# Per-engine step order of the windowed-attention slot, rescheduled on the tensor, scalar and vector engines

A Trainium2 kernel in raw Bass, reviewed for correctness before it was run.

## The reference

~~~python
import numpy as np
import jax
import jax.numpy as jnp
def _softmax(x, axis=-1):
    return jax.nn.softmax(x, axis=axis)
def _gelu(x):
    return jax.nn.gelu(x, approximate=True)
def _silu(x):
    return jax.nn.silu(x)
def _sigmoid(x):
    return jax.nn.sigmoid(x)
def _layernorm(x, axis=-1, eps=1e-05):
    m = jnp.mean(x, axis=axis, keepdims=True)
    v = jnp.var(x, axis=axis, keepdims=True)
    return (x - m) / jnp.sqrt(v + eps)
def _scatter_add(tgt, idx, src, axis=0):
    return tgt.at[idx].add(src)
def _segment_sum(src, seg, n):
    return jax.ops.segment_sum(src, seg, n)
kernel_name = 'mk_adaln_d1_jaxref_r8_37ece9'
def setup_inputs(seed: int=0):
    np.random.seed(seed)
    _w = jnp.asarray
    def _L0_attn_setup():
        import jax, jax.numpy as jnp
        import numpy as np
        INFTY_APPROX = 1e+30
        ROTARY_BASE = 10000.0
        D_HEAD = 128
        def rope(x, base=ROTARY_BASE):
            *_, length, width = x.shape
            half = width // 2
            positions = jnp.arange(length)[:, None].astype(jnp.float32)
            ang_freqs = jnp.power(base, -jnp.arange(half) / half)[None, :]
            radians = positions * ang_freqs
            cos = jnp.cos(radians).astype(x.dtype)[None, None]
            sin = jnp.sin(radians).astype(x.dtype)[None, None]
            even, odd = jnp.split(x, 2, axis=-1)
            return jnp.concatenate([even * cos - odd * sin, even * sin + odd * cos], axis=-1)
        key = jax.random.key(seed)
        ks = jax.random.split(key, 5)
        B, T, M, H, D = (2, 256, 128, 8, D_HEAD)
        x = jax.random.normal(ks[0], (B, T, M), dtype=jnp.float32)
        scale = M ** (-0.5)
        wq = jax.random.normal(ks[1], (M, H, D), dtype=jnp.float32) * scale
        wk = jax.random.normal(ks[2], (M, H, D), dtype=jnp.float32) * scale
        wv = jax.random.normal(ks[3], (M, H, D), dtype=jnp.float32) * scale
        wo = jax.random.normal(ks[4], (H, D, M), dtype=jnp.float32) * scale
        return {'x': x, 'wq': wq, 'wk': wk, 'wv': wv, 'wo': wo}
    _L0_attn_in = _L0_attn_setup()
    def _L0_ffn_setup():
        import jax, jax.numpy as jnp
        import numpy as np
        DIM = 128
        DEPTH = 6
        HEADS = 16
        DIM_HEAD = 64
        WINDOW = 32
        INNER = HEADS * DIM_HEAD
        DIM_INNER = int(DIM * 4 * 2 / 3)
        QK_SCALE = 8.0
        def shift_tokens(t):
            a, s = jnp.split(t, 2, -1)
            s = jnp.pad(s, ((0, 0), (1, 0), (0, 0)))[:, :-1]
            return jnp.concatenate([a, s], -1)
        def l2norm(t):
            return t / jnp.maximum(jnp.linalg.norm(t, axis=-1, keepdims=True), 1e-12)
        def rotate_half(x):
            x1, x2 = jnp.split(x, 2, -1)
            return jnp.concatenate([-x2, x1], -1)
        def rotary_tables(n):
            half = jnp.arange(0, DIM_HEAD, 2, dtype=jnp.float32)
            inv_freq = 1.0 / 10000.0 ** (half / DIM_HEAD)
            t = jnp.arange(n, dtype=jnp.float32)
            freqs = t[:, None] * inv_freq[None, :]
            freqs = jnp.concatenate([freqs, freqs], -1)
            base_scale = (half + 0.4 * DIM_HEAD) / (1.4 * DIM_HEAD)
            power = (t - n // 2) / (WINDOW // 2)
            scale = base_scale[None, :] ** power[:, None]
            scale = jnp.concatenate([scale, scale], -1)
            return (freqs, scale)
        def local_attention(q, k, v):
            b, h, n, d = q.shape
            w = WINDOW
            nw = n // w
            bq = q.reshape(b, h, nw, w, d)
            bk = k.reshape(b, h, nw, w, d)
            bv = v.reshape(b, h, nw, w, d)
            def look(t):
                p = jnp.pad(t, ((0, 0), (0, 0), (1, 0), (0, 0), (0, 0)))
                return jnp.concatenate([p[:, :, :nw], p[:, :, 1:]], axis=3)
            bk2, bv2 = (look(bk), look(bv))
            seq = jnp.arange(n).reshape(nw, w)
            seq_p = jnp.pad(seq, ((1, 0), (0, 0)), constant_values=-1)
            jt = jnp.concatenate([seq_p[:nw], seq_p[1:]], axis=1)
            it = seq[:, :, None]
            jb = jt[:, None, :]
            mask = (it < jb) | (it > jb + w) | (jb == -1)
            sim = jnp.einsum('bhwie,bhwje->bhwij', bq, bk2) * QK_SCALE
            sim = jnp.where(mask, -jnp.finfo(sim.dtype).max, sim)
            attn = jax.nn.softmax(sim, -1)
            out = jnp.einsum('bhwij,bhwje->bhwie', attn, bv2)
            return out.reshape(b, h, n, d)
        def attn_layer(x, Wqkv, qs, ksc, Wo):
            b, n, _ = x.shape
            qkv = x @ Wqkv
            q, k, v = jnp.split(qkv, 3, -1)
            sh = lambda t: t.reshape(b, n, HEADS, DIM_HEAD).transpose(0, 2, 1, 3)
            q, k, v = (sh(q), sh(k), sh(v))
            q = l2norm(q) * qs
            k = l2norm(k) * ksc
            freqs, scale = rotary_tables(n)
            cos, sin = (jnp.cos(freqs), jnp.sin(freqs))
            q = q * cos * scale + rotate_half(q) * sin * scale
            inv = 1.0 / scale
            k = k * cos * inv + rotate_half(k) * sin * inv
            out = local_attention(q, k, v)
            out = out.transpose(0, 2, 1, 3).reshape(b, n, INNER)
            return out @ Wo
        def ffn_layer(x, g, bln, W1, b1, W2, b2):
            mu = x.mean(-1, keepdims=True)
            var = ((x - mu) ** 2).mean(-1, keepdims=True)
            xn = (x - mu) / jnp.sqrt(var + 1e-05) * g + bln
            hg = xn @ W1 + b1
            a, gate = jnp.split(hg, 2, -1)
            return a * jax.nn.gelu(gate, approximate=False) @ W2 + b2
        key = jax.random.key(seed)
        ks = jax.random.split(key, 8)
        B, N = (2, 256)
        init = lambda k, shape: jax.random.normal(k, shape, jnp.float32) * 0.02
        return {'x': jax.random.normal(ks[0], (B, N, DIM), jnp.float32), 'Wqkv': init(ks[1], (DEPTH, DIM, 3 * INNER)), 'q_scale': jnp.ones((DEPTH, DIM_HEAD), jnp.float32), 'k_scale': jnp.ones((DEPTH, DIM_HEAD), jnp.float32), 'Wo': init(ks[2], (DEPTH, INNER, DIM)), 'ln_g': jnp.ones((DEPTH, DIM), jnp.float32), 'ln_b': jnp.zeros((DEPTH, DIM), jnp.float32), 'W1': init(ks[3], (DEPTH, DIM, 2 * DIM_INNER)), 'b1': jnp.zeros((DEPTH, 2 * DIM_INNER), jnp.float32), 'W2': init(ks[4], (DEPTH, DIM_INNER, DIM)), 'b2': jnp.zeros((DEPTH, DIM), jnp.float32)}
    _L0_ffn_in = _L0_ffn_setup()
    _L0_c = _w((lambda *s: np.random.randn(*s).astype(np.float32) * 0.05)(8, 128))
    _L0_wmod = _w((lambda *s: np.random.randn(*s).astype(np.float32) * 0.05)(128, 6 * 128) * 128 ** (-0.5))
    _d = {'L0_attn_x': _L0_attn_in['x'], 'L0_attn_wq': _L0_attn_in['wq'], 'L0_attn_wk': _L0_attn_in['wk'], 'L0_attn_wv': _L0_attn_in['wv'], 'L0_attn_wo': _L0_attn_in['wo'], 'L0_ffn_Wqkv': _L0_ffn_in['Wqkv'], 'L0_ffn_q_scale': _L0_ffn_in['q_scale'], 'L0_ffn_k_scale': _L0_ffn_in['k_scale'], 'L0_ffn_Wo': _L0_ffn_in['Wo'], 'L0_ffn_ln_g': _L0_ffn_in['ln_g'], 'L0_ffn_ln_b': _L0_ffn_in['ln_b'], 'L0_ffn_W1': _L0_ffn_in['W1'], 'L0_ffn_b1': _L0_ffn_in['b1'], 'L0_ffn_W2': _L0_ffn_in['W2'], 'L0_ffn_b2': _L0_ffn_in['b2'], 'L0_c': _L0_c, 'L0_wmod': _L0_wmod}
    _x0 = _d['L0_attn_x']
    _d['L0_attn_x'] = jax.random.normal(jax.random.fold_in(jax.random.key(seed), 1), (8, 256, 128), dtype=_x0.dtype)
    del _x0
    return _d
def reference(L0_attn_x, L0_attn_wq, L0_attn_wk, L0_attn_wv, L0_attn_wo, L0_ffn_Wqkv, L0_ffn_q_scale, L0_ffn_k_scale, L0_ffn_Wo, L0_ffn_ln_g, L0_ffn_ln_b, L0_ffn_W1, L0_ffn_b1, L0_ffn_W2, L0_ffn_b2, L0_c, L0_wmod):
    def _L0_attn_ref(x, wq, wk, wv, wo):
        import jax, jax.numpy as jnp
        import numpy as np
        INFTY_APPROX = 1e+30
        ROTARY_BASE = 10000.0
        D_HEAD = 128
        def rope(x, base=ROTARY_BASE):
            *_, length, width = x.shape
            half = width // 2
            positions = jnp.arange(length)[:, None].astype(jnp.float32)
            ang_freqs = jnp.power(base, -jnp.arange(half) / half)[None, :]
            radians = positions * ang_freqs
            cos = jnp.cos(radians).astype(x.dtype)[None, None]
            sin = jnp.sin(radians).astype(x.dtype)[None, None]
            even, odd = jnp.split(x, 2, axis=-1)
            return jnp.concatenate([even * cos - odd * sin, even * sin + odd * cos], axis=-1)
        B, T, M = x.shape
        q = jnp.einsum('bim,mhd->bhid', x, wq)
        k = jnp.einsum('bim,mhd->bhid', x, wk)
        v = jnp.einsum('bim,mhd->bhid', x, wv)
        q = rope(q)
        k = rope(k)
        s = jnp.einsum('bhid,bhjd->bhij', q, k) / jnp.asarray(D_HEAD, q.dtype)
        i = jnp.arange(T)[:, None]
        j = jnp.arange(T)[None, :]
        mask = (i < j)[None, None]
        s = s - jnp.asarray(INFTY_APPROX, s.dtype) * mask
        p = jax.nn.softmax(s, axis=-1)
        o = jnp.einsum('bhij,bhjd->bhid', p, v)
        return jnp.einsum('bhid,hdm->bim', o, wo)
    def _L0_ffn_ref(x, Wqkv, q_scale, k_scale, Wo, ln_g, ln_b, W1, b1, W2, b2):
        import jax, jax.numpy as jnp
        import numpy as np
        DIM = 128
        DEPTH = 6
        HEADS = 16
        DIM_HEAD = 64
        WINDOW = 32
        INNER = HEADS * DIM_HEAD
        DIM_INNER = int(DIM * 4 * 2 / 3)
        QK_SCALE = 8.0
        def shift_tokens(t):
            a, s = jnp.split(t, 2, -1)
            s = jnp.pad(s, ((0, 0), (1, 0), (0, 0)))[:, :-1]
            return jnp.concatenate([a, s], -1)
        def l2norm(t):
            return t / jnp.maximum(jnp.linalg.norm(t, axis=-1, keepdims=True), 1e-12)
        def rotate_half(x):
            x1, x2 = jnp.split(x, 2, -1)
            return jnp.concatenate([-x2, x1], -1)
        def rotary_tables(n):
            half = jnp.arange(0, DIM_HEAD, 2, dtype=jnp.float32)
            inv_freq = 1.0 / 10000.0 ** (half / DIM_HEAD)
            t = jnp.arange(n, dtype=jnp.float32)
            freqs = t[:, None] * inv_freq[None, :]
            freqs = jnp.concatenate([freqs, freqs], -1)
            base_scale = (half + 0.4 * DIM_HEAD) / (1.4 * DIM_HEAD)
            power = (t - n // 2) / (WINDOW // 2)
            scale = base_scale[None, :] ** power[:, None]
            scale = jnp.concatenate([scale, scale], -1)
            return (freqs, scale)
        def local_attention(q, k, v):
            b, h, n, d = q.shape
            w = WINDOW
            nw = n // w
            bq = q.reshape(b, h, nw, w, d)
            bk = k.reshape(b, h, nw, w, d)
            bv = v.reshape(b, h, nw, w, d)
            def look(t):
                p = jnp.pad(t, ((0, 0), (0, 0), (1, 0), (0, 0), (0, 0)))
                return jnp.concatenate([p[:, :, :nw], p[:, :, 1:]], axis=3)
            bk2, bv2 = (look(bk), look(bv))
            seq = jnp.arange(n).reshape(nw, w)
            seq_p = jnp.pad(seq, ((1, 0), (0, 0)), constant_values=-1)
            jt = jnp.concatenate([seq_p[:nw], seq_p[1:]], axis=1)
            it = seq[:, :, None]
            jb = jt[:, None, :]
            mask = (it < jb) | (it > jb + w) | (jb == -1)
            sim = jnp.einsum('bhwie,bhwje->bhwij', bq, bk2) * QK_SCALE
            sim = jnp.where(mask, -jnp.finfo(sim.dtype).max, sim)
            attn = jax.nn.softmax(sim, -1)
            out = jnp.einsum('bhwij,bhwje->bhwie', attn, bv2)
            return out.reshape(b, h, n, d)
        def attn_layer(x, Wqkv, qs, ksc, Wo):
            b, n, _ = x.shape
            qkv = x @ Wqkv
            q, k, v = jnp.split(qkv, 3, -1)
            sh = lambda t: t.reshape(b, n, HEADS, DIM_HEAD).transpose(0, 2, 1, 3)
            q, k, v = (sh(q), sh(k), sh(v))
            q = l2norm(q) * qs
            k = l2norm(k) * ksc
            freqs, scale = rotary_tables(n)
            cos, sin = (jnp.cos(freqs), jnp.sin(freqs))
            q = q * cos * scale + rotate_half(q) * sin * scale
            inv = 1.0 / scale
            k = k * cos * inv + rotate_half(k) * sin * inv
            out = local_attention(q, k, v)
            out = out.transpose(0, 2, 1, 3).reshape(b, n, INNER)
            return out @ Wo
        def ffn_layer(x, g, bln, W1, b1, W2, b2):
            mu = x.mean(-1, keepdims=True)
            var = ((x - mu) ** 2).mean(-1, keepdims=True)
            xn = (x - mu) / jnp.sqrt(var + 1e-05) * g + bln
            hg = xn @ W1 + b1
            a, gate = jnp.split(hg, 2, -1)
            return a * jax.nn.gelu(gate, approximate=False) @ W2 + b2
        for i in range(DEPTH):
            x = attn_layer(shift_tokens(x), Wqkv[i], q_scale[i], k_scale[i], Wo[i]) + x
            x = ffn_layer(shift_tokens(x), ln_g[i], ln_b[i], W1[i], b1[i], W2[i], b2[i]) + x
        return x
    x = L0_attn_x
    mod = (_silu(L0_c) @ L0_wmod).reshape(L0_c.shape[0], 6, 1, -1)
    sa, ca, ga, sb, cb, gb = (mod[:, 0], mod[:, 1], mod[:, 2], mod[:, 3], mod[:, 4], mod[:, 5])
    ga = (2 * (ga >= 0) - 1) * jnp.maximum(jnp.abs(ga), 0.25)
    gb = (2 * (gb >= 0) - 1) * jnp.maximum(jnp.abs(gb), 0.25)
    h = _layernorm(x, axis=-1) * (1 + ca) + sa
    x = x + ga * _L0_attn_ref(h, L0_attn_wq, L0_attn_wk, L0_attn_wv, L0_attn_wo)
    h = _layernorm(x, axis=-1) * (1 + cb) + sb
    x = x + gb * _L0_ffn_ref(h, L0_ffn_Wqkv, L0_ffn_q_scale, L0_ffn_k_scale, L0_ffn_Wo, L0_ffn_ln_g, L0_ffn_ln_b, L0_ffn_W1, L0_ffn_b1, L0_ffn_W2, L0_ffn_b2)
    return x
_drawn_inputs = setup_inputs
def setup_inputs(seed=0):
    import zlib
    import numpy as np
    out = dict(_drawn_inputs(seed))
    spreads = {'L0_ffn_q_scale': (1.0, 0.6),
     'L0_ffn_k_scale': (1.0, 0.6),
     'L0_ffn_ln_g': (1.0, 0.6),
     'L0_ffn_ln_b': (0.0, 0.8),
     'L0_ffn_b1': (0.0, 0.8),
     'L0_ffn_b2': (0.0, 0.662)}
    factors = {'L0_attn_wq': 6.164, 'L0_attn_wk': 6.152, 'L0_ffn_W1': 7.452, 'L0_ffn_W2': 7.314}
    for name, (base, spread) in spreads.items():
        noise = np.random.default_rng([zlib.crc32(name.encode()), seed]).standard_normal(out[name].shape)
        drawn = base * np.exp(spread * noise) if base else spread * noise
        out[name] = jnp.asarray(drawn.astype(out[name].dtype))
    for name, factor in factors.items():
        out[name] = (out[name] * factor).astype(out[name].dtype)
    return out
~~~

## The kernel before

This version passed the check below.

Parts that the change does not touch are left out, as marked.

~~~python
from contextlib import ExitStack
import numpy as np
import concourse.bass as bass
from concourse import mybir
F32 = mybir.dt.float32
BF16 = mybir.dt.bfloat16
ACT = mybir.ActivationFunctionType
ALU = mybir.AluOpType
AX = mybir.AxisListType
P = 128
B, T, M = 8, 256, 128
NT = T // P
CH = 512
INNER = 1024
GROUPS = INNER // CH
DEPTH, HB, DB, WIN = 6, 16, 64, 32
NW = T // WIN
HA, DA = 8, 128
F = int(M * 4 * 2 / 3)
FCH = [min(P, F - n) for n in range(0, F, P)]
half = M // 2
FT = CH // P
FP = B * NT // FT
NEG = -1.0e30
QK = GROUPS * NT * 2
NCH = GROUPS * NT * 3
UNITS = 4
PAIRS = HB // 2
EPS = 1e-5
NEWTON = 3
I32 = mybir.dt.int32
FNORM = 4 + 3 * NEWTON
NORM = 4 + 3 * NEWTON
PERM = None
NAMES = {}
PERM_A = None
NAMES_A = {}
# ... lines 38 to 51 left out
def build(nc, x, wq, wk, wv, wo, Wqkv, q_scale, k_scale, Wo, ln_g, ln_b, W1, b1, W2, b2, c, wmod,
          eye_in, masks_in, ropeA_in, ropeB_in, out):
    with ExitStack() as ctx:
        def sb(name, shape, dt=F32):
            return ctx.enter_context(nc.sbuf_tensor(name, shape, dt))
        def ev(name, per, credit=0, step=1):
            e = Ev(ctx.enter_context(nc.semaphore(name)), per, credit, step)
# ... lines 59 to 139 left out
        def bank(name):
            return ctx.enter_context(nc.psum_tensor(name, [P, CH], F32))
# ... lines 142 to 483 left out
        def slot_a(en, e, it, b, g, F_, K_, L_, nxt=False):
            ib, gb_ = (it, g - 1) if g else (it - 1, GROUPS - 1)
            il, gl = it - 1, g
            c0, j0 = 6 * g, 4 * g
            jb, h0 = 4 * gb_, 4 * gb_
            hl = 4 * gl + 3
            steps = []
            F = lambda f, *a, on=True: steps.append((F_ and on, f, a))
            K = lambda f, *a, on=True: steps.append((K_ and on, f, a))
            L = lambda f, *a, on=True: steps.append((L_ and on, f, a))
            first, second = g == 0, g == 1
            if en == "pe":
                F(proj_a, it, c0)
                L(turn_p_a, il, hl)
                K(turn_a, ib, jb)
                F(proj_a, it, c0 + 1)
                K(turn_a, ib, jb + 1)
                L(values_a, il, hl, *((a_hc, it) if first and F_ else ()))
                K(turn_a, ib, jb + 2)
                F(proj_a, it, c0 + 2)
                K(turn_a, ib, jb + 3)
                L(out_a, il, on=second)
                K(scores_a, ib, h0)
                F(proj_a, it, c0 + 3)
                K(scores_a, ib, h0 + 1)
                L(modulation, il, (it, 3) if K_ else (il, 7), on=second)
                F(proj_a, it, c0 + 4)
                K(turn_p_a, ib, h0)
                K(scores_a, ib, h0 + 2)
                K(values_a, ib, h0, *((a_y, il, 0) if second and L_ else ()))
                K(turn_p_a, ib, h0 + 1)
                K(scores_a, ib, h0 + 3)
                F(proj_a, it, c0 + 5)
                K(values_a, ib, h0 + 1)
                K(turn_p_a, ib, h0 + 2)
                F(norm1_turn, it + 1, on=second and nxt)
                K(values_a, ib, h0 + 2)
            if en == "act":
# ... lines 522 to 525 left out
                K(turn_copy_a, ib, jb + 2)
                F(move_v_a, it, c0 + 2)
                K(turn_copy_a, ib, jb + 3)
                K(exponent_a, ib, h0)
# ... lines 530 to 535 left out
                K(exponent_a, ib, h0 + 3)
                F(move_v_a, it, c0 + 5)
                K(copy_p_a, ib, h0 + 2)
                K(copy_o_a, ib, h0 + 1)
                K(copy_o_a, ib, h0 + 2)
            if en == "dve":
                ln_on = nxt and first
                chain = norm1_chain(e, it + 1) if first else norm2_chain(e, il)
                link = lambda *a: next(chain, None)
                def links(n):
                    for _ in range(n):
                        F(link, on=first and nxt)
                        L(link, on=second)
                F(rotate_a, it, j0)
                F(norm1_stats, it + 1, b + 1, on=ln_on)
                F(rotate_a, it, j0 + 1)
                K(max_a, ib, h0)
                F(rotate_a, it, j0 + 2)
                K(max_a, ib, h0 + 1)
                L(gates, il, b - 1, on=second)
                K(soft_norm_a, ib, h0)
                L(residual_a, il, b - 1, on=second)
                links(1)
                K(soft_norm_a, ib, h0 + 1)
                links(2)
                K(max_a, ib, h0 + 2)
                links(3)
                F(rotate_a, it, j0 + 3)
                links(1)
                K(max_a, ib, h0 + 3)
                links(2)
                K(soft_norm_a, ib, h0 + 2)
                links(4)
                F(norm1, it + 1, b + 1, on=ln_on)
                L(norm2, il, b - 1, on=second)
                K(soft_norm_a, ib, h0 + 3)
                F(modulate1, it + 1, on=second and nxt)
            if en == "pool":
                F(add_a, it, j0)
                F(pick1, it + 1, b + 1, on=second and nxt)
                F(add_a, it, j0 + 1)
                L(spread, il, b - 1, on=second)
                F(add_a, it, j0 + 2)
                F(add_a, it, j0 + 3)
                L(modulate2, il, b - 1, on=second)
            if PERM_A:
# ... lines 582 to 617 left out
        def xt_shift(e, it):
# ... lines 619 to 621 left out
            e.copy(xsT[64:P, 1:T], pM[64:P, 0:T - 1]).then_inc(b_xs.sem, 1)
        def proj(e, it, c_):
            g, t, kind = chunk(c_)
            if c_ == 0:
                done(e, b_xs, it)
            bank_read(e, it, c_, b_ab, b_ev)
            e.matmul(pQ[c_ % 2][:, :], xsT[:, t * P:(t + 1) * P], wqkvB[:, kind, g * CH:(g + 1) * CH],
                     start=True, stop=True).then_inc(b_pj.sem, 1)
        def square(e, it, j):
            g, t, kind = j // 4, (j % 4) // 2, j % 2
            c_ = g * 6 + t * 3 + kind
            done(e, b_pj, it, c_)
            free(e, b_ss, it, j, 2)
            e.activation(sq[:, j % 2, :], pQ[c_ % 2][:, :], ACT.Square).then_inc(b_sq.sem, 1)
        def move_v(e, it, c_):
            g, t, kind = chunk(c_)
            done(e, b_pj, it, c_)
            free(e, b_pv, it, 4 * g + 3, PAIRS)
            e.copy(v[g][:, t, :], pQ[c_ % 2][:, :]).then_inc(b_ev.sem, 1)
        def rotate(e, it, j):
            g, t, kind = j // 4, (j % 4) // 2, j % 2
            c_ = g * 6 + t * 3 + kind
            done(e, b_sq, it, j)
            free(e, b_rs, it, g * NORM, GROUPS * NORM)
            e.tensor_reduce(ss[:, j, :], sq[:, j % 2, :].rearrange("p (h d) -> p h d", d=DB),
                            AX.X, ALU.add).then_inc(b_ss.sem, 1)
            free(e, b_ad, it, j, 2)
            free(e, b_qn, it, j, QK)
            r = pQ[c_ % 2][:, :].rearrange("p (h s d) -> p h s d", s=2, d=DB // 2)
            shape = [P, 8, 2, DB // 2]
            cos, sin = (rope[:, t:t + 1, 2 * kind + n, :].rearrange("p o (s d) -> p o s d", s=2)
                        .to_broadcast(shape) for n in range(2))
            oa, ob = (y.rearrange("p (h s d) -> p h s d", s=2, d=DB // 2)
                      for y in (ra[:, j, :], rb[:, j % 2, :]))
            e.tensor_tensor(oa, r, cos, ALU.mult)
            e.tensor_tensor(ob, r[:, :, ::-1, :], sin, ALU.mult).then_inc(b_ab.sem, 1)
        def rotate_add(e, it, j):
            done(e, b_ab, it, j)
            e.tensor_tensor(ra[:, j, :], ra[:, j, :], rb[:, j % 2, :], ALU.add).then_inc(b_ad.sem, 1)
        flat = lambda y: y.rearrange("p n h -> p (n h)")
        y_ = flat(rs[:, :, :])
        def norm_chain(e, it, g):
            k = [g * NORM]
            def then(i):
                i.then_inc(b_rs.sem, 1)
                k[0] += 1
            def before():
                done(e, b_rs, it, k[0] - 1)
            t, h = nt[:, 0, :], nt[:, 1, :]
            done(e, b_ss, it, 4 * g + 3)
            then(e.tensor_scalar(sx[:, :], flat(ss[:, 4 * g:4 * g + 4, :]), 1e-24, None, ALU.max))
            yield
            before()
            then(e.tensor_scalar(t.bitcast(I32), sx[:, :].bitcast(I32), 1, None, ALU.arith_shift_right))
            yield
            before()
            done(e, b_qn, it, 4 * g - 1)
            then(e.tensor_scalar(y_.bitcast(I32), t.bitcast(I32), -1.0, float(0x5F3759DF), ALU.mult, ALU.add))
            then(e.tensor_scalar(h, sx[:, :], -0.5, None, ALU.mult))
            yield
            for _ in range(NEWTON):
                before()
                then(e.tensor_tensor(t, y_, y_, ALU.mult))
                yield
                before()
                then(e.tensor_tensor(t, t, h, ALU.mult))
                yield
                before()
                then(e.scalar_tensor_tensor(y_, t, 1.5, y_, ALU.add, ALU.mult))
                yield
        def normalise(e, it, j):
            done(e, b_ad, it, j)
            done(e, b_rs, it, (j // 4) * NORM + NORM - 1)
            free(e, b_tr, it, j, 4)
            e.tensor_tensor(qn[:, j % 4, :].rearrange("p (h d) -> p h d", d=DB),
                            ra[:, j, :].rearrange("p (h d) -> p h d", d=DB),
                            rs[:, j % 4, :].unsqueeze(2).to_broadcast([P, 8, DB]), ALU.mult)\
             .then_inc(b_qn.sem, 1)
        def turn(e, it, j):
            done(e, b_qn, it, j)
            free(e, b_tc, it, j, 1)
            for p in range(4):
                i = e.transpose(pT[:, p * P:(p + 1) * P], qn[:, j % 4, p * P:(p + 1) * P], ident)
            i.then_inc(b_tr.sem, 1)
        def turn_copy(e, it, j):
            g, t, isk = j // 4, (j % 4) // 2, j % 2
            done(e, b_tr, it, j)
            if j % 4 == 0:
                free(e, b_S, it, 2 * g + 1, UNITS)
            if isk:
                e.copy(kT[g][:, :, WIN + t * P:WIN + (t + 1) * P],
                       pT[:, :].rearrange("p (h q) -> p h q", h=4)).then_inc(b_tc.sem, 1)
            else:
                for s in range(2):
                    i = e.copy(qd[g][64 * s:64 * s + 64, :, 4 * t:4 * t + 4, WIN * s:WIN * s + WIN],
                               pT[64 * s:64 * s + 64, :].rearrange("p (h w q) -> p h w q", h=4, w=4))
                i.then_inc(b_tc.sem, 1)
        def scores(e, it, u):
            g, s = u // 2, u % 2
            done(e, b_tc, it, 4 * g + 3)
            free(e, b_sub, it, u, 2)
            e.matmul(pS[s][:, :], ident16[:, :], maskB[:, :], start=True, stop=False, skip_group_check=True)
            for p2 in range(2):
                for w in range(NW):
                    lo = p2 * 256 + (w // 2) * 64
                    i = e.matmul(pS[s][64 * (w % 2):64 * (w % 2) + 64, lo:lo + 64],
                                 qd[g][:, 2 * (u % 2) + p2, w, :],
                                 kT[g][:, 2 * (u % 2) + p2, WIN * w:WIN * w + 2 * WIN],
                                 start=False, stop=True, skip_group_check=True)
            i.then_inc(b_S.sem, 1)
        def less_max(e, it, u):
            s = u % 2
            done(e, b_S, it, u)
            sc = pS[s][:, :].rearrange("p (n k) -> p n k", k=64)
            e.tensor_reduce(mx[:, s, :], sc, AX.X, ALU.max).then_inc(b_mx.sem, 1)
            done(e, b_mx, it, u)
            free(e, b_ex, it, u, 2)
            e.tensor_tensor(dif[:, s, :].rearrange("p (n k) -> p n k", k=64), sc,
                            mx[:, s, :].unsqueeze(2).to_broadcast([P, 8, 64]), ALU.subtract)\
             .then_inc(b_sub.sem, 1)
        def exponent(e, it, u):
            s = u % 2
            done(e, b_sub, it, u)
            free(e, b_pt, it, u, 2)
            e.activation(pr[:, s, :], dif[:, s, :], ACT.Exp, scale=8.0).then_inc(b_ex.sem, 1)
        def row_sums(e, it, u):
            s = u % 2
            done(e, b_ex, it, u)
            e.tensor_reduce(sm[:, s, :], pr[:, s, :].rearrange("p (n k) -> p n k", k=64),
                            AX.X, ALU.add).then_inc(b_sm.sem, 1)
            done(e, b_sm, it, u)
            e.reciprocal(rl[:, s, :], sm[:, s, :]).then_inc(b_rl.sem, 1)
        def soft_norm(e, it, u):
            s = u % 2
            done(e, b_rl, it, u)
            y = pr[:, s, :].rearrange("p (n k) -> p n k", k=64)
            e.tensor_tensor(y, y, rl[:, s, :].unsqueeze(2).to_broadcast([P, 8, 64]), ALU.mult)\
             .then_inc(b_pn.sem, 1)
        def turn_p(e, it, u):
            done(e, b_pn, it, u)
            free(e, b_pc, it, u, 1)
            for n in range(4):
                i = e.transpose(pP[:, n * P:(n + 1) * P], pr[:, u % 2, n * P:(n + 1) * P], ident)
            i.then_inc(b_pt.sem, 1)
        def copy_p(e, it, u):
            done(e, b_pt, it, u)
            free(e, b_pv, it, 2 * u + 1, 4)
            dst = pt[:, u % 2, :, :, :, :].rearrange("p n a b k -> p (n a) b k")
            src = pP[:, :].rearrange("p (n k) -> p n k", k=64)
            for h in range(2):
                i = e.copy(dst[64 * h:64 * h + 64, :, h, :], src[64 * h:64 * h + 64, :, :])
            i.then_inc(b_pc.sem, 1)
        def values(e, it, k, first=False, nxt=True):
            u, g, p2, pair = k // 2, k // 4, k % 2, k % 4
            if p2 == 0:
                done(e, b_pc, it, u)
            if pair == 0:
                done(e, b_ev, it, 2 * g + 1)
                done(e, b_vs[g], it)
            free(e, b_oc, it, k, 2)
            if k == 0 and not first:
                done(e, b_wx, it - 1)
            if k == 1 and nxt:
                done(e, b_xs, it + 1)
            o = pV[k % 2][:, :].rearrange("p (t a c q) -> p t a c q", t=NT, a=2, c=2)
            for t in range(NT):
                for par in range(2):
                    i = e.matmul(o[:, t, :, par, :], (v if par else vs)[g][:, t, pair * P:(pair + 1) * P],
                                 pt[:, u % 2, 2 * p2 + t, par, :, :], start=(t == 0 and par == 0), stop=True,
                                 skip_group_check=True)
            i.then_inc(b_pv.sem, 1)
        def copy_o(e, it, k):
            done(e, b_pv, it, k)
            if k == 0:
                free(e, b_wo, it, 0, 1)
            o = pV[k % 2][:, :].rearrange("p (w h q) -> p w h q", h=2, q=WIN)
            for h in range(2):
                i = e.copy(oT[64 * h:64 * h + 64, k, :].rearrange("p (w q) -> p w q", q=WIN),
                           o[64 * h:64 * h + 64, :, h, :])
            i.then_inc(b_oc.sem, 1)
        def out_proj(e, it):
            done(e, b_oc, it, PAIRS - 1)
            for t in range(NT):
                for k in range(PAIRS):
                    i = e.matmul(pO[:, t * M:(t + 1) * M], oT[:, k, t * P:(t + 1) * P], woB[:, k, :],
                                 start=(k == 0), stop=(k == PAIRS - 1))
            i.then_inc(b_wo.sem, 1)
        def out_add(e, it, b):
            done(e, b_wo, it)
            xd = xr[:, bass.ds(b * NT, NT), :]
            e.tensor_tensor(xd, pO[:, 0:T].rearrange("p (t m) -> p t m", t=NT), xd, ALU.add)\
             .then_inc(b_wx.sem, 1)
        def move_values(e, it, g):
            done(e, b_ev, it, 2 * g + 1)
            settle(e, e_hold)
            free(e, b_pv, it, 4 * g + 3, PAIRS)
            settle(e, e_hold)
            e.dma_start(vs[g][WIN:P, :, :], v[g][0:P - WIN, :, :]).then_inc(b_vs[g].sem, 16)
            e.dma_start(vs[g][0:WIN, 1, :], v[g][P - WIN:P, 0, :]).then_inc(b_vs[g].sem, 16)
        def slot(en, e, it, b, g, F_, K_, L_, first=False, nxt=False):
            ib, gb_ = (it, g - 1) if g else (it - 1, GROUPS - 1)
            il, gl = it - 1, g
            c0, j0 = 6 * g, 4 * g
            jb, u0, k0 = 4 * gb_, 2 * gb_, 4 * gb_
            ul, kl = 2 * gl + 1, 4 * gl + 2
            more = g == 0 or nxt
            ia, ca, ja = (it, 6, 4) if g == 0 else (it + 1, 0, 0)
            steps = []
            F = lambda f, *a, on=True: steps.append((F_ and on, f, a))
            K = lambda f, *a, on=True: steps.append((K_ and on, f, a))
            L = lambda f, *a, on=True: steps.append((L_ and on, f, a))
            if en == "pe":
                L(turn_p, il, ul)
                K(turn, ib, jb)
                F(proj, it, c0 + 1)
                K(turn, ib, jb + 1)
                L(values, il, kl)
                K(turn, ib, jb + 2)
                F(proj, it, c0 + 2)
                L(values, il, kl + 1)
                K(turn, ib, jb + 3)
                F(proj, it, c0 + 3)
                K(scores, ib, u0)
                F(proj, it, c0 + 4)
                K(scores, ib, u0 + 1)
                F(proj, it, c0 + 5)
                L(out_proj, il, on=g == 1)
                F(xt_turn, it + 1, on=nxt)
                K(turn_p, ib, u0)
                F(proj, ia, ca, on=more)
                K(values, ib, k0, first, nxt)
                K(values, ib, k0 + 1, first, nxt)
            if en == "act":
                L(copy_p, il, ul)
                K(turn_copy, ib, jb)
                F(square, it, j0 + 1)
                K(turn_copy, ib, jb + 1)
                L(copy_o, il, kl)
                K(turn_copy, ib, jb + 2)
                F(move_v, it, c0 + 2)
                K(turn_copy, ib, jb + 3)
                L(copy_o, il, kl + 1)
                F(square, it, j0 + 2)
                K(exponent, ib, u0)
                F(square, it, j0 + 3)
                F(move_v, it, c0 + 5)
                K(exponent, ib, u0 + 1)
                F(xt_shift, it + 1, on=nxt)
                F(square, ia, ja, on=more)
                K(copy_p, ib, u0)
                K(copy_o, ib, k0)
                K(copy_o, ib, k0 + 1)
            if en == "dve":
                chain = norm_chain(e, it, g)
                link = lambda *a: next(chain, None)
                def links(n):
                    for _ in range(n):
                        F(link)
                F(rotate, it, j0 + 1)
                K(less_max, ib, u0)
                F(rotate, it, j0 + 2)
                K(row_sums, ib, u0)
                F(rotate, it, j0 + 3)
                links(2)
                K(less_max, ib, u0 + 1)
                links(3)
                L(out_add, il, b - 1, on=g == 1)
                links(2)
                K(row_sums, ib, u0 + 1)
                links(6)
                F(rotate, ia, ja, on=more)
            if en == "pool":
                F(rotate_add, it, j0 + 1)
                F(rotate_add, it, j0 + 2)
                K(soft_norm, ib, u0)
                F(xt_copy, it + 1, b + 1, on=nxt)
                F(rotate_add, it, j0 + 3)
                K(soft_norm, ib, u0 + 1)
                F(normalise, it, j0)
                F(normalise, it, j0 + 1)
                F(rotate_add, ia, ja, on=more)
                F(normalise, it, j0 + 2)
                F(normalise, it, j0 + 3)
            if PERM:
                steps = [steps[n] for n in PERM[en]]
            elif g and nxt and not isinstance(b, int):
                NAMES[en] = [f.__name__ for _, f, a in steps]
            for on, f, a in steps:
                if on:
                    f(e, *a)
        def b_pass(en, e, l, b, first=False, last=False):
            it = l * B + b
            slot(en, e, it, b, 0, True, not first, not first)
            slot(en, e, it, b, 1, True, True, not first, first, not last)
        def b_attention(en, e, l):
            if en == "pool":
                xt_copy(e, l * B, 0)
                rotate_add(e, l * B, 0)
            if en == "pe":
                xt_turn(e, l * B)
                proj(e, l * B, 0)
            if en == "act":
                xt_shift(e, l * B)
                square(e, l * B, 0)
            if en == "dve":
                rotate(e, l * B, 0)
            b_pass(en, e, l, 0, first=True)
            with e.Fori(1, B - 1) as b:
                b_pass(en, e, l, b)
            b_pass(en, e, l, B - 1, last=True)
            slot(en, e, (l + 1) * B, B, 0, False, True, True)
        def attention_to_feed_forward(en, e, l):
            il, nx = (l + 1) * B - 1, l * FP
            done(e, e_w1, l)
            settle(e, e_hold)
            if en == "pe":
                turn_p(e, il, 3)
                done(e, b_pc, il, 3)
                settle(e, e_hold)
                done(e, b_wx, l * B + 1)
                settle(e, e_hold)
                l_shift(e, nx, 0)
                values(e, il, 6)
                values(e, il, 7)
                out_proj(e, il)
                l_turn(e, nx)
            if en == "act":
                copy_p(e, il, 3)
                copy_o(e, il, 6)
                copy_o(e, il, 7)
            if en == "dve":
                l_second(e, nx)
                l_stats(e, nx, 0)
                done(e, f_st, nx, 1)
                for _ in rsqrt_chain(e, f_rs, nx, frs[:, :], fmv[:, :, 1], fnt):
                    pass
                done(e, b_tr, il, 7)
                l_norm(e, nx)
                out_add(e, il, B - 1)
                l_scale(e, nx)
            if en == "pool":
                done(e, b_wx, l * B + 1)
                settle(e, e_hold)
                l_first(e, nx, 0)
                l_bias(e, nx, 0)
        tiles = lambda f: bass.ds(f * FT, FT)
        def l_shift(e, it, f):
            free(e, f_xs, it, 0, 1)
            e.matmul(pP[:, 0:FT * half], down, xr[:, tiles(f), half:M], start=True, stop=False,
                     skip_group_check=True)
            o = pP[:, 0:FT * half].rearrange("p (b t m) -> p b t m", t=NT, m=half)
            e.matmul(o[:, :, 1, :], wrap, xr[:, tiles(f), half:M].rearrange("p (b t) m -> p b t m", t=NT)[:, :, 0, :],
                     start=False, stop=True, skip_group_check=True).then_inc(f_sh.sem, 1)
        def l_first(e, it, f):
            free(e, f_ln, it, 0, 1)
            settle(e, e_hold)
            e.tensor_copy(fx[:, :, 0:half], xr[:, tiles(f), 0:half]).then_inc(f_xa.sem, 1)
        def l_second(e, it):
            done(e, f_sh, it)
            free(e, f_ln, it, 0, 1)
            e.tensor_copy(fx[:, :, half:M], pP[:, 0:FT * half].rearrange("p (t m) -> p t m", m=half)).then_inc(f_xs.sem, 1)
        def l_stats(e, it, f):
            done(e, f_xa, it)
            settle(e, e_hold)
            done(e, f_xs, it)
            settle(e, e_hold)
            moments(e, f_st, it, fst, fmv, [fx[:, t, :] for t in range(FT)])
        def l_norm(e, it):
            done(e, f_rs, it, FNORM - 1)
            free(e, f_lt, it, 0, 1)
            for t in range(FT):
                i = e.tensor_scalar(fln[:, t, :], fx[:, t, :], fmv[:, t, 0:1], frs[:, t:t + 1],
                                    ALU.subtract, ALU.mult)
            i.then_inc(f_ln.sem, 1)
        def l_bias(e, it, f):
            done(e, f_sh, it)
            settle(e, e_hold)
            done(e, f_xa, it)
            settle(e, e_hold)
            xd = xr[:, tiles(f), :]
            e.tensor_tensor(xd, xd, b2b[:, :, :].to_broadcast([P, FT, M]), ALU.add).then_inc(f_xb.sem, 1)
        def l_turn(e, it):
            done(e, f_ln, it)
            free(e, f_xn, it, 0, 1)
            for t in range(FT):
                i = e.transpose(pT[:, t * P:(t + 1) * P], fln[:, t, :], ident)
            i.then_inc(f_lt.sem, 1)
        def l_scale(e, it):
            done(e, f_lt, it)
            free(e, f_h, it, 2, 3)
            e.tensor_scalar(xnT, pT[:, :], lng[:, 0:1], lnb[:, 0:1], ALU.mult, ALU.add)\
             .then_inc(f_xn.sem, 1)
        def m_hidden(e, it, n):
            k = FCH[n]
            if n == 0:
                done(e, f_xn, it)
            done(e, f_G, it, (-1, -2, 0)[n])
            for h, bk in ((1, pS), (0, pQ)):
                i = e.matmul(bk[n % 2][0:k, :], w1[:, h * F + n * P:h * F + n * P + k], xnT,
                             start=True, stop=True)
            i.then_inc(f_h.sem, 1)
        def m_warm(e):
            e.activation(warm[:, 1:2], warm[:, 0:1], ACT.Gelu)
        def m_gelu(e, it, n):
            k = FCH[n]
            done(e, f_h, it, n)
            done(e, f_G, it, n - 2 if n else -1)
            e.activation(gel[0:k, n % 2, :], pS[n % 2][0:k, :], ACT.Gelu, bias=b1c[0:k, 1, n:n + 1])\
             .then_inc(f_ge.sem, 1)
        def m_gate(e, it, n):
            k = FCH[n]
            done(e, f_ge, it, n)
            free(e, f_y, it, n, 3)
            e.scalar_tensor_tensor(gT[0:k, n, :], pQ[n % 2][0:k, :], b1c[0:k, 0, n:n + 1], gel[0:k, n % 2, :],
                                   ALU.add, ALU.mult).then_inc(f_G.sem, 1)
        def m_out(e, it, n):
            k = FCH[n]
            done(e, f_G, it, n)
            if n == 0:
                free(e, f_x, it, 0, 1)
            for t in range(FT):
                i = e.matmul(pO[:, t * P:(t + 1) * P], gT[0:k, n, t * P:(t + 1) * P], w2[0:k, n, :],
                             start=(n == 0 and t == 0), stop=(n == 2), skip_group_check=True)
            i.then_inc(f_y.sem, 1)
        def m_add(e, it, f):
            done(e, f_xb, it)
            done(e, f_y, it, 2)
            xd = xr[:, tiles(f), :]
            e.tensor_tensor(xd, pO[:, :].rearrange("p (t m) -> p t m", t=FT), xd, ALU.add).then_inc(f_x.sem, 1)
        def f_slot(en, e, it, f, M_, L_):
            steps = []
            m = lambda fn, *a: steps.append((M_, fn, a))
            n_ = lambda fn, *a: steps.append((L_, fn, a))
            nx = it + 1
            if en == "pe":
                n_(l_shift, nx, f + 1)
                m(m_hidden, it, 0)
                m(m_hidden, it, 1)
                m(m_out, it, 0)
                m(m_hidden, it, 2)
                m(m_out, it, 1)
                n_(l_turn, nx)
                m(m_out, it, 2)
            if en == "act":
                m(m_warm)
                for n in range(3):
                    m(m_gelu, it, n)
            if en == "dve":
                chain = rsqrt_chain(e, f_rs, nx, frs[:, :], fmv[:, :, 1], fnt)
                link = lambda *a: next(chain, None)
                n_(l_second, nx)
                n_(l_stats, nx, f + 1)
                n_(done, f_st, nx, 1)
                n_(link)
                m(m_gate, it, 0)
                for _ in range(5):
                    n_(link)
                m(m_gate, it, 1)
                for _ in range(7):
                    n_(link)
                n_(l_norm, nx)
                m(m_gate, it, 2)
                n_(l_scale, nx)
                m(m_add, it, f)
            if en == "pool":
                n_(l_first, nx, f + 1)
                n_(l_bias, nx, f + 1)
            for on, fn, a in steps:
# ... lines 1090 to 1251 left out
_INS = ["L0_attn_x", "L0_attn_wq", "L0_attn_wk", "L0_attn_wv", "L0_attn_wo", "L0_ffn_Wqkv", "L0_ffn_q_scale",
        "L0_ffn_k_scale", "L0_ffn_Wo", "L0_ffn_ln_g", "L0_ffn_ln_b", "L0_ffn_W1", "L0_ffn_b1", "L0_ffn_W2",
        "L0_ffn_b2", "L0_c", "L0_wmod"]
def kernel(**inputs):
# ... lines 1256 to 1262 left out
    for name, a in arrays.items():
        args.append(nc.dram_tensor(f"in_{name}", a.shape, mybir.dt.from_np(a.dtype), kind="ExternalInput").ap())
    args.append(nc.dram_tensor("out_0", (B, T, M), F32, kind="ExternalOutput").ap())
# ... lines 1266 to 1269 left out
~~~

## The change

The change reorders the software pipeline of `slot` so that the front stage (projection, squares, rotary) of the current group starts earlier. The `proj` steps c0+1 to c0+5 move up on the tensor engine, `square` and `move_v` move up on the scalar engine, and `rotate` moves up on the vector engine. The Newton links of the normalisation chain are spread differently, and their total stays at 13. No step body, buffer or semaphore changes, so every wait inside the steps should keep guarding its data.

~~~diff
--- before.py
+++ after.py
@@ -830,41 +830,41 @@
             F = lambda f, *a, on=True: steps.append((F_ and on, f, a))
             K = lambda f, *a, on=True: steps.append((K_ and on, f, a))
             L = lambda f, *a, on=True: steps.append((L_ and on, f, a))
             if en == "pe":
+                F(proj, it, c0 + 1)
                 L(turn_p, il, ul)
                 K(turn, ib, jb)
-                F(proj, it, c0 + 1)
+                F(proj, it, c0 + 2)
                 K(turn, ib, jb + 1)
                 L(values, il, kl)
+                F(proj, it, c0 + 3)
                 K(turn, ib, jb + 2)
-                F(proj, it, c0 + 2)
                 L(values, il, kl + 1)
                 K(turn, ib, jb + 3)
-                F(proj, it, c0 + 3)
+                F(proj, it, c0 + 4)
                 K(scores, ib, u0)
-                F(proj, it, c0 + 4)
+                F(proj, it, c0 + 5)
                 K(scores, ib, u0 + 1)
-                F(proj, it, c0 + 5)
                 L(out_proj, il, on=g == 1)
                 F(xt_turn, it + 1, on=nxt)
                 K(turn_p, ib, u0)
                 F(proj, ia, ca, on=more)
                 K(values, ib, k0, first, nxt)
                 K(values, ib, k0 + 1, first, nxt)
             if en == "act":
+                F(square, it, j0 + 1)
                 L(copy_p, il, ul)
                 K(turn_copy, ib, jb)
-                F(square, it, j0 + 1)
+                F(move_v, it, c0 + 2)
                 K(turn_copy, ib, jb + 1)
+                F(square, it, j0 + 2)
                 L(copy_o, il, kl)
                 K(turn_copy, ib, jb + 2)
-                F(move_v, it, c0 + 2)
+                L(copy_o, il, kl + 1)
                 K(turn_copy, ib, jb + 3)
-                L(copy_o, il, kl + 1)
-                F(square, it, j0 + 2)
+                F(square, it, j0 + 3)
                 K(exponent, ib, u0)
-                F(square, it, j0 + 3)
                 F(move_v, it, c0 + 5)
                 K(exponent, ib, u0 + 1)
                 F(xt_shift, it + 1, on=nxt)
                 F(square, ia, ja, on=more)
@@ -877,17 +877,17 @@
                 def links(n):
                     for _ in range(n):
                         F(link)
                 F(rotate, it, j0 + 1)
+                F(rotate, it, j0 + 2)
                 K(less_max, ib, u0)
-                F(rotate, it, j0 + 2)
+                F(rotate, it, j0 + 3)
+                links(1)
                 K(row_sums, ib, u0)
-                F(rotate, it, j0 + 3)
                 links(2)
                 K(less_max, ib, u0 + 1)
-                links(3)
+                links(4)
                 L(out_add, il, b - 1, on=g == 1)
-                links(2)
                 K(row_sums, ib, u0 + 1)
                 links(6)
                 F(rotate, ia, ja, on=more)
             if en == "pool":
~~~

## The check

The check is the build for the chip, then a run in the instruction-level simulator with its race detector on. The run must end, and the outputs must be finite and agree with the reference within bounds. The ways it can end:

A. it passes
B. a data race: two accesses to the same memory (SBUF, PSUM or DRAM) that nothing orders, a PSUM bank conflict among them
C. a semaphore race: a wait that different increments can meet, or an increment or clear that is not ordered with a wait and can change what the wait sees
D. deadlock or hang: instructions wait on each other for ever, whether the build finds the cycle, the simulator stops, or the run times out
E. NaN or inf turns up in an output or on the way
F. wrong values: finite, but they differ from the reference by more than the check allows
G. a read of memory that was never written or still holds another tile's data, or an access out of bounds
H. the build refuses the kernel: no space, an operand or instruction that the hardware rules do not allow, or a check of the builder such as low-precision accumulation
I. the chip stops the program with an error

## The review, before the run

Only issue order changes, so every step keeps its own waits. Races are therefore unlikely. The main risk is a wait that now sits ahead of the work that must satisfy it.

**Projection banks `pQ[c_ % 2]`.** `proj` waits through `bank_read` for the reader of chunk c-2.
- c0+2 needs `rotate` j0, issued in the previous slot or the prologue.
- c0+3 needs `rotate` j0+1, the first vector step.
- c0+4 needs `move_v` c0+2, and c0+5 needs `rotate` j0+2.
- No cycle arises among the front steps alone.

**Vector chain.** The generator has 12 yields, and `links` is called 1+2+4+6 = 13 times, so the chain finishes. Link 1 waits on `b_ss` for 4g+3, and `rotate` j0+3 still precedes it. Link 3 now comes before `less_max` u0+1. Its `done(e, b_qn, it, 4 * g - 1)` is met by the previous slot's pool work. Safe.

**`sq`, `rb`, `ra`, `ss`.** Each keeps its `free` wait. Two adjacent rotates use different `j % 2` halves. `rotate` j0+2 needs `rotate_add` j0, which the pool issues in the preceding slot or the prologue. Safe.

**`pV`, `pO`, `pM`.** The relative order of `values`, `out_proj`, `xt_turn` and the later `values` is unchanged. Safe.

**`v[g]`.** This is the place that deserves the least trust. `move_v` carries `free(e, b_pv, it, 4 * g + 3, PAIRS)`. With 8 pairs per trip, it waits for `values(it-1, 4g+3)`. In slot (it, g), `L(values, il, kl + 1)` has il = it-1 and kl+1 = 4g+3, so it is that very step, in the same slot. The wait is genuine, since that step still reads `v[g]`.

The new scalar order is `square` j0+1, `copy_p`, `turn_copy` jb, **`move_v` c0+2**, **`turn_copy` jb+1**, and so on. The new tensor order is `proj` c0+1, `turn_p`, `turn` jb, `proj` c0+2, `turn` jb+1, `values` kl, `proj` c0+3, **`turn` jb+2**, **`values` kl+1**.

`turn` has a single `pT` bank and waits with `free(e, b_tc, it, j, 1)`. So `turn` jb+2 needs `turn_copy` jb+1.

Numbers for layer 0, it = 1, g = 0, the first slot with F, K and L all on (il = ib = 0, kl = 2, jb = 4):
- `move_v(1, 2)` needs 1·8+3-8+1 = 4 `values` increments of `b_pv`. Values 0 and 1 ran in the previous slot, and value 2 runs in this one, giving 3. The fourth is `values(0, 3)`.
- `values(0, 3)` sits behind `turn(0, 6)` on the tensor queue.
- `turn(0, 6)` needs 6 `turn_copy` increments of `b_tc`. Copies 0 to 4 have run, giving 5.
- The sixth, `turn_copy(0, 5)`, sits behind `move_v(1, 2)` on the scalar queue.

Both engines issue in program order, so neither wait can ever be met. The cycle is `move_v` → `values` kl+1 → `turn` jb+2 → `turn_copy` jb+1 → `move_v`. The vector and pool engines then starve. `PERM` is `None` in the code shown, so nothing reorders the steps back.

The old order avoided this. `move_v` stood after `turn_copy` jb+2, so everything ahead of `values` kl+1 on the tensor engine could already proceed.

**Earlier slots.** Slot (0, 0) has F only and slot (0, 1) has F and K. There no `values` increment of `b_pv` is needed yet, so `move_v` passes. Tracing both slots on all four engines shows no stall, so the run gets as far as it = 1.

**Numerics, shapes, dtypes.** No expression, operand or allocation changed, so a wrong value, NaN or build refusal has no source here.

Chances: A 3%, B 1%, C 1%, D 93%, E 0%, F 1%, G 1%, H 0%, I 0%.

Forecast: D.

## The result

The version deadlocked.

~~~text
DeadlockException: Deadlock detected!
simulate(): machine quiescent with 15 timeline(s) still parked — deadlock:
  core 0 I-1974: parked on SemWait { wait: SyncWait { sync_type: semaphore, id: 150, ant_name: Some("b_sq"), wait_mode: sem_ge_reg, wait_value: None, wait_reg: Some("DVE_tmp_1971") }, receive_overhead_ns: 11 }
  core 0 I-217: parked on SemWait { wait: SyncWait { sync_type: semaphore, id: 149, ant_name: Some("b_ev"), wait_mode: sem_ge_reg, wait_value: None, wait_reg: Some("SP_tmp_214") }, receive_overhead_ns: 0 }
  core 0 I-3396: parked on SemWait { wait: SyncWait { sync_type: semaphore, id: 169, ant_name: Some("b_pv"), wait_mode: sem_ge_reg, wait_value: None, wait_reg: Some("Activation_tmp_3393") }, receive_overhead_ns: 8 }
  core 0 I-3398: parked on DeviceAcquire { device: Engine { engine: Activation, component: WAIT_STAGE }, role: OTHER, parts: DeviceParts { mask: 65535, mode: 0 } }
  core 0 I-4920: parked on DeviceAcquire { device: Engine { engine: PE, component: WAIT_STAGE }, role: OTHER, parts: DeviceParts { mask: 65535, mode: 0 } }
  core 0 I-4920: parked on SemWait { wait: SyncWait { sync_type: semaphore, id: 157, ant_name: Some("b_tc"), wait_mode: sem_ge_reg, wait_value: None, wait_reg: Some("PE_tmp_4917") }, receive_overhead_ns: 29 }
  core 0 I-4921: parked on DeviceAcquire { device: Engine { engine: PE, component: WAIT_STAGE }, role: OTHER, parts: DeviceParts { mask: 65535, mode: 0 } }
  core 0 I-4922: parked on DeviceAcquire { device: Engine { engine: PE, component: WAIT_STAGE }, role: OTHER, parts: DeviceParts { mask: 65535, mode: 0 } }
  core 0 I-4923: parked on DeviceAcquire { device: Engine { engine: PE, component: WAIT_STAGE }, role: OTHER, parts: DeviceParts { mask: 65535, mode: 0 } }
  core 0 I-4925: parked on DeviceAcquire { device: Engine { engine: PE, component: WAIT_STAGE }, role: OTHER, parts: DeviceParts { mask: 65535, mode: 0 } }
  core 0 I-551: parked on SemWait { wait: SyncWait { sync_type: semaphore, id: 153, ant_name: Some("b_ab"), wait_mode: sem_ge_reg, wait_value: None, wait_reg: Some("Pool_tmp_548") }, receive_overhead_ns: 35 }
  core 0 I-5900: parked on DeviceAcquire { device: Engine { engine: Pool, component: WAIT_STAGE }, role: OTHER, parts: DeviceParts { mask: 65535, mode: 0 } }
  Core 0: ACT waits for PE, PE waits for ACT.
  The program has branches, so an instruction said to be still to come may never run.
[cut]
~~~

## The repair

A later version passed the same check. Against the failing version:

~~~diff
--- before.py
+++ after.py
@@ -849,23 +849,23 @@
                 F(xt_turn, it + 1, on=nxt)
                 K(turn_p, ib, u0)
                 F(proj, ia, ca, on=more)
                 K(values, ib, k0, first, nxt)
                 K(values, ib, k0 + 1, first, nxt)
             if en == "act":
                 F(square, it, j0 + 1)
                 L(copy_p, il, ul)
                 K(turn_copy, ib, jb)
-                F(move_v, it, c0 + 2)
                 K(turn_copy, ib, jb + 1)
                 F(square, it, j0 + 2)
                 L(copy_o, il, kl)
                 K(turn_copy, ib, jb + 2)
+                F(move_v, it, c0 + 2)
                 L(copy_o, il, kl + 1)
                 K(turn_copy, ib, jb + 3)
                 F(square, it, j0 + 3)
                 K(exponent, ib, u0)
                 F(move_v, it, c0 + 5)
                 K(exponent, ib, u0 + 1)
                 F(xt_shift, it + 1, on=nxt)
                 F(square, ia, ja, on=more)
                 K(copy_p, ib, u0)
~~~

## Which parts matter

Each of these was run through the same check:

- only the part of the repair at lines 858 to 858 (from `F(move_v, it, c0 + 2)`) of the failing version: deadlocked, as before
- only the part of the repair at lines 863 to 863 (from `L(copy_o, il, kl + 1)`) of the failing version: failed with a data race ("PsumBankConflict: PSUM bank conflict (core 0): Activation READ(pQ0) and the earlier PE WRITE(pQ0) both use PSUM bank 0, partitions 0-31, and nothing orders them: the earlier instruction is PE instruction #1090 and engine Activation is only synchronized with PE instructions through #1089. Two engines may not access one 2048-byte PSUM bank within the same 32-partition quadrant at the same time, reads included and whether or not their bytes overlap (here partitions 0-127 on PE and 0-127 on Activation): the bank is one single-ported RAM per partition and the")

## Why

The fault is where `F(move_v, it, c0 + 2)` stands in the scalar engine's list. The change put it between `K(turn_copy, ib, jb)` and `K(turn_copy, ib, jb + 1)`.

`move_v` overwrites `v[g]`, so before its copy it calls `free(e, b_pv, it, 4 * g + 3, PAIRS)`. `PAIRS` is 8, so in trip `it` this waits for the values step `4 * g + 3` of trip `it - 1`. In the same slot, `il` is `it - 1` and `kl + 1` is `4 * gl + 3` with `gl = g`. The step waited for is therefore `L(values, il, kl + 1)` of that very slot.

The code order of the failing version is:

- Scalar: `square` j0+1, `copy_p`, `turn_copy` jb, `move_v` c0+2, `turn_copy` jb+1, and so on.
- Tensor: `proj` c0+1, `turn_p`, `turn` jb, `proj` c0+2, `turn` jb+1, `values` kl, `proj` c0+3, `turn` jb+2, `values` kl+1.

On the scalar queue, `move_v` c0+2 stands before `turn_copy` jb+1. On the tensor queue, `turn` jb+2 stands before `values` kl+1. `move_v` waits for `values` kl+1. That step is behind `turn` jb+2, which waits for `turn_copy` jb+1 through `free(e, b_tc, it, j, 1)`, because `pT` is a single bank. `turn_copy` jb+1 is behind `move_v`, which closes the cycle.

The first slot with all three stages on is layer 0, `it = 1`, `g = 0`.
- `move_v` needs 8+3-8+1 = 4 `values` increments of `b_pv`. Values 0 and 1 of trip 0 ran one slot earlier and value 2 runs in this slot, so the count is 3.
- `turn` of trip 0, j = 6, needs 6 `turn_copy` increments of `b_tc`. Copies 0 to 4 have run, so the count is 5.

The message agrees: a scalar instruction is parked on `b_pv`, a tensor one on `b_tc`, and the tool reports "ACT waits for PE, PE waits for ACT". The other waits follow:
- `rotate` j0+2 needs the `square` held behind `move_v` (`b_sq`).
- `rotate_add` j0+2 then lacks `b_ab`.
- The wait on `b_ev` fits `move_values`, though the list that issues it is left out.

The repair deletes `move_v` c0+2 at that place and inserts it after `turn_copy` jb+2. `turn_copy` jb+1 and jb+2 are now ahead of it, so `turn` jb+2 and then `values` kl+1 can proceed, and the wait is met. This is a cure: the wait itself is unchanged and still protects `v[g]`.

The two hunks are the halves of one move, and neither works alone.
- Line 858 alone leaves no `move_v` c0+2, so `b_ev` gets one increment per group where `done(e, b_ev, it, 2 * g + 1)` counts two. That run also deadlocked. Its message is not printed, so its cycle may differ.
- Line 863 alone runs the step twice. The first copy's `b_ev` increment can release the `proj` that rewrites `pQ[0]`, while the second copy still reads it. Of the `proj` steps, that second copy waits only for c0+2, through `b_pj`. The reported conflict on `pQ0` fits this. That run says nothing about whether the original cycle remains.

The moved `proj`, `square` and `rotate` steps, the moved `copy_o` and the new split of `links` stay in the passing version, so they are not the fault. On the tensor queue, `turn` jb+2 already preceded `values` kl+1 before the change.

The bodies of `free`, `done` and `bank_read` are left out, and their counting is inferred from how they are called. Whether placing `move_v` directly after `turn_copy` jb+1 would suffice was not run.

## On a chip

The same program would hang on a chip. The waits are plain semaphore waits in two in-order streams, and the Trainium skill's page "Debugging Trainium Hangs" lists an unsatisfiable set of semaphore waits as a cause of kernel hangs. The tensor engine's reordering would not help, since the skill's page "TensorE: Matmul & The Clock Gate" says that it only pulls weight loads ahead and keeps matmuls in program order.

## The review in hindsight

The review was right in both letter and cause. The deciding step was resolving the wait in `move_v` to a concrete step: "il = it-1 and kl+1 = 4g+3, so it is that very step, in the same slot." It then wrote the scalar and tensor orders side by side and found `turn_copy` jb+1 trapped behind `move_v`.

The counts, `b_pv` 3 of 4 and `b_tc` 5 of 6, name the two semaphores on which the tool found the scalar and tensor engines parked. The prediction that the vector and pool engines would starve also matched, as `b_sq` and `b_ab`. Its remark that the old order kept `move_v` after `turn_copy` jb+2 is exactly the place the repair restores. The printed evidence shows no real flaw.

## What to carry to other kernels

When steps are reordered on several in-order engines, resolve each moved step's buffer-reuse wait to the exact step that satisfies it, and find that step's place in its own queue. Then check that nothing ahead of that step needs work now queued behind the waiter. Do this at least in the first slot where all pipeline stages are on, because the prologue slots can pass with waits that do not yet bind. A step that moves must also still run exactly once, since the runs with it missing or doubled failed too.
